# A change to a kernel

A Trainium2 kernel in raw Bass. Each change is traced through the code before it is run; then its result is given, and at the end why.

## The inputs

From the reference program:

~~~python
kernel_name = 'mk_decoder_preln_d2_seqx_r4_65a980'
~~~

The reference program's inputs, by name, type and shape:

~~~text
x: float32 [32, 128, 256]
ctx_1024: float32 [32, 128, 256]
mask_SxS2_bk0: bool [128, 128]
L0_attn_Wqkv: float32 [256, 768]
L0_attn_bqkv: float32 [768]
L0_attn_Wout: float32 [256, 256]
L0_attn_bout: float32 [256]
L0_xattn_Wq: float32 [256, 256]
L0_xattn_bq: float32 [256]
L0_xattn_Wk: float32 [256, 256]
L0_xattn_bk: float32 [256]
L0_xattn_Wv: float32 [256, 256]
L0_xattn_bv: float32 [256]
L0_xattn_We: float32 [256, 512]
L0_xattn_be: float32 [256]
L0_ffn_gate_W: float32 [8, 256]
L0_ffn_gate_b: float32 [8]
L0_ffn_wi_W: float32 [1024, 256]
L0_ffn_wi_b: float32 [1024]
L0_ffn_wo_W: float32 [256, 1024]
L0_ffn_wo_b: float32 [256]
L0_ffn_lora_A: float32 [8, 4, 256]
L0_ffn_lora_B: float32 [8, 1024, 4]
L1_attn_W_query: float32 [16, 256, 16]
L1_attn_W_key: float32 [16, 256, 16]
L1_attn_W_val: float32 [16, 256, 16]
L1_attn_W_out: float32 [16, 16, 256]
L1_xattn_wq: float32 [256, 256]
L1_xattn_bq: float32 [256]
L1_xattn_wk: float32 [256, 256]
L1_xattn_bk: float32 [256]
L1_xattn_wv: float32 [256, 256]
L1_xattn_bv: float32 [256]
L1_xattn_wo: float32 [256, 256]
L1_xattn_bo: float32 [256]
L1_ffn_W_fc: float32 [1024, 256]
L1_ffn_ln_w: float32 [1024]
L1_ffn_ln_b: float32 [1024]
L1_ffn_W_proj: float32 [256, 1024]
~~~

## The kernel

This version passes the check below. Parts that the changes do not touch are left out, as marked.

~~~python
import numpy as np
import concourse.bass as bass
from concourse import mybir
from contextlib import ExitStack
FP32 = mybir.dt.float32
F32R = mybir.dt.float32r
BF16 = mybir.dt.bfloat16
U8 = mybir.dt.uint8
U32 = mybir.dt.uint32
ALU = mybir.AluOpType
ACT = mybir.ActivationFunctionType
AXX = mybir.AxisListType.X
P = 128
NB = 32
D = 256
KC = D // P
# ... lines 17 to 19 left out
H, DH = 16, 16
QH = 4
HV = 2
NQ = H // QH
STEPS = PAIR * NQ
# ... lines 25 to 31 left out
X_SEQS = 4
X_LOADS = NB // X_SEQS
MASKED = -4.0e9
def at_least(eng, sem, value):
    if not isinstance(value, int) or value > 0:
        eng.wait_ge(sem, value)
# ... lines 38 to 44 left out
class Names:
    def __init__(self, nc, ctx, stage, before=None):
        self.nc, self.ctx, self.stage, self.before = nc, ctx, stage, before
        self.sem_ctx, self.sems = ExitStack(), []
    def sb(self, name, shape, dt=FP32):
        return self.ctx.enter_context(self.nc.sbuf_tensor(f"{self.stage}_{name}", shape, dt))
    def ps(self, name):
        return self.ctx.enter_context(self.nc.psum_tensor(f"{self.stage}_{name}", [P, 512], FP32))
    def sem(self, name):
        handle = self.sem_ctx.enter_context(self.nc.semaphore(f"{self.stage}_{name}"))
        self.sems.append(handle)
        return handle
# ... lines 57 to 64 left out
def three_pass(pe, out, w_hi, w_lo, m_hi, m_lo, chunks, begins=True, ends=True):
    last = None
    for k in range(chunks):
        for n, (w, m) in enumerate(((w_hi, m_hi), (w_lo, m_hi), (w_hi, m_lo))):
            last = pe.matmul(out, w(k), m(k), start=(begins and k == 0 and n == 0), stop=(ends and k == chunks - 1 and n == 2))
    return last
class Constants:
    def __init__(self, nm, a):
# ... lines 73 to 78 left out
        self.loaded, self.ready, self.set_ok = nm.sem("consts_loaded"), nm.sem("consts_ready"), nm.sem("consts_set")
    def load(self, sp):
        for k, src in self.from_dram.items():
            sp.dma_start(self.tiles[k][:], src).then_inc(self.loaded, 16)
# ... lines 83 to 88 left out
    def prepare(self, dve):
# ... lines 90 to 92 left out
        dve.tensor_scalar(tiles["neg_ident_b"][:], tiles["ident"][:], -1.0, None, ALU.mult).then_inc(self.ready, 1)
def fill(pe, consts, bank, n):
    for _ in range(n):
        pe.matmul(bank[:, 0:P], consts["ones"][:], consts["ones"][:], start=True, stop=True, skip_group_check=True)
class GroupNorm:
    def __init__(self, sems, stage, x_res, consts, buffers, on_act=False):
        self.x_res, self.minus_half, self.eps = x_res, consts["minus_half"], consts["ln_eps"]
        self.ident = consts["ident"]
        self.stats, self.moments, self.mark, self.var_eps, self.rstd, self.xn, self.hi, self.lo, self.offset = buffers
        self.minus_one = consts["minus_one"]
        self.link, self.var_ok, self.rstd_ok, self.xn_ok, self.full, self.hi_ok, self.lo_ok = (
            sems.sem(f"{stage}_{n}") for n in ("ln_link", "var_ok", "rstd_ok", "xn_ok", "pt_full", "pt_hi", "pt_lo"))
        if on_act:
            self.offset_ok, self.minus_ok = sems.sem(f"{stage}_offset_ok"), sems.sem(f"{stage}_minus_ok")
    @staticmethod
    def buffers(nm, parity):
        return [nm.sb(f"{name}{parity}", shape, dt) for name, shape, dt in (
            ("stats", [P, PAIR, 6], FP32), ("moments", [P, PAIR, 2], FP32), ("ln_mark", [P, 1], FP32),
            ("var_eps", [P, PAIR], FP32), ("rstd", [P, PAIR], FP32), ("xn", [P, PAIR, D], FP32),
            ("xT_hi", [P, KC, TOK], F32R), ("xT_lo", [P, KC, TOK], F32R), ("offset", [P, PAIR], FP32))]
    def x(self, w, b):
        return self.x_res[:, w * PAIR + b, :] if isinstance(w, int) else \
            self.x_res[:, bass.ds(w * PAIR + b, 1), :].rearrange("p b d -> p (b d)")
    def x_group(self, w):
        return self.x_res[:, w * PAIR:(w + 1) * PAIR, :] if isinstance(w, int) else \
            self.x_res[:, bass.ds(w * PAIR, PAIR), :]
# ... lines 119 to 156 left out
    def act_high(self, act, w, bank, hi=None):
        act.wait_ge(self.full, w + 1)
        act.activation((self.hi if hi is None else hi)[:], chunked(bank), ACT.Copy).then_inc(self.hi_ok, 1)
# ... lines 160 to 163 left out
class Context:
    def __init__(self, sems, stage, ctx_dram, tiles):
        self.dram, self.tiles = ctx_dram, tiles
        self.loaded = [sems.sem(f"{stage}_cx_in{i}") for i in range(2)]
    def load(self, sp, w, parity):
        src = self.dram[:, w * PAIR:(w + 1) * PAIR, :] if isinstance(w, int) else self.dram[:, bass.ds(w * PAIR, PAIR), :]
        sp.dma_start(self.tiles[parity][:], src).then_inc(self.loaded[parity], 16)
    def act_high(self, act, w, parity, hi):
        act.wait_ge(self.loaded[parity], 16 * ((w // 2) + 1) if isinstance(w, int) else cx_count(w, parity))
        return act.activation(hi[:], self.tiles[parity][:], ACT.Copy)
    def pool_low(self, pool, parity, hi, lo):
        return pool.tensor_tensor(lo[:], self.tiles[parity][:], f32(hi[:]), ALU.subtract)
    def load_first(self, sp):
        for w in range(2):
            self.load(sp, w, w)
    def load_rest(self, sp, transposed):
        with sp.Fori(1, NG // 2) as i:
            for parity in range(2):
                sp.wait_ge(transposed, i * 2 + parity - 1)
                self.load(sp, i * 2 + parity, parity)
# ... lines 184 to 193 left out
class SplitWeights:
    def __init__(self, sems, stage):
        self.w_in, self.hi_ok, self.w_ok = (sems.sem(f"{stage}_{n}") for n in ("w_in", "w_hi_ok", "w_ok"))
        self.of, self.loads, self.pieces = stage, [], []
        self.first = NG - 2
    def load(self, sp):
        for dst, src in self.loads:
            sp.dma_start(dst, src).then_inc(self.w_in, 16)
    def wait_in(self, eng):
        eng.wait_ge(self.w_in, 16 * len(self.loads))
# ... lines 204 to 207 left out
    def high(self, act, i):
        raw, hi, _ = self.pieces[i]
        act.activation(hi, raw, ACT.Copy).then_inc(self.hi_ok, 1)
    def dve_piece(self, dve, i):
        raw, hi, lo = self.pieces[i]
        dve.wait_ge(self.hi_ok, i + 1)
        dve.tensor_tensor(lo, raw, f32(hi), ALU.subtract).then_inc(self.w_ok, 1)
    def prepare_act(self, act):
        for i in range(len(self.pieces)):
            self.act_piece(act, i)
    def prepare_dve(self, dve):
        for i in range(len(self.pieces)):
            self.dve_piece(dve, i)
# ... lines 221 to 223 left out
    def dve_slot(self, dve, slot, banks):
        if 1 <= slot <= len(self.pieces):
            self.dve_piece(dve, slot - 1)
# ... lines 227 to 233 left out
class AttentionWeights(SplitWeights):
    def __init__(self, sems, stage, arena, w_dram, rows, rope=False):
        super().__init__(sems, stage)
        self.w_dram, self.rows, self.rope = w_dram, rows, rope
        self.hi, self.lo = arena.sb([P, KC, 4 * D], F32R), arena.sb([P, KC, 4 * D], F32R)
        self.bias_cols = self.v_cols = self.row_o = self.q_mul = None
        if rows:
            self.bias_cols, self.v_cols, self.row_o = arena.sb([P, 4]), arena.sb([P, KC]), arena.sb([P, PAIR, D])
            self.q_mul = arena.sb([P, TOK])
        if rope:
            self.w_fold, self.w_ahead = sems.sem(f"{stage}_w_fold"), [sems.sem(f"{stage}_w_ahead{k}") for k in range(KC)]
# ... lines 245 to 250 left out
    def arrange(self, nm=None, turned=None):
        self.loads = [(self.raw[:, :, n * D:n * D + src.shape[2]], src) for n, src in self.w_dram]
        self.ahead = []
        into = {"bias_cols": self.bias_cols, "v_cols": self.v_cols, "row_o": self.row_o, "q_mul": self.q_mul}
        if self.rope:
            self.turned, self.bias_turned = turned, nm.sb("bias_turned", [P, 4])
            into.update({"w_turned": self.turned, "bias_turned": self.bias_turned})
# ... lines 258 to 264 stand in the diff
            self.ahead[0] += [rows[n] for n in first if self.rows[n][0] != "w_turned"]
            self.loads = [(dst[:, :, 2 * D:], src[:, :, 2 * D:])] + self.loads[1:len(self.w_dram)] + \
                [rows[n] for n in range(len(rows)) if n not in first]
        halves = [(k, slice(n * 2 * D, (n + 1) * 2 * D)) for n in range(2) for k in range(KC)]
        self.pieces = [(self.raw[:, k, cols], self.hi[:, k, cols], self.lo[:, k, cols]) for k, cols in halves]
    def load_ahead(self, sp):
        for k in range(KC):
            for dst, src in self.ahead[k]:
                sp.dma_start(dst, src).then_inc(self.w_ahead[k], 16)
    def fold(self, dve, turn_sign):
        new = self.raw[:, :, 0:2 * D].rearrange("p k (h e) -> p k h e", e=DH)
        turned = self.turned[:].rearrange("p k (h e) -> p k h e", e=DH)
        for k in range(KC):
            dve.wait_ge(self.w_ahead[k], 16 * len(self.ahead[k]))
            if k == 0:
                dve.scalar_tensor_tensor(self.bias_cols[:], self.bias_turned[:], turn_sign, self.bias_cols[:],
# ... lines 281 to 290 left out
class RoutedWeights(SplitWeights):
# ... lines 292 to 318 left out
    def dve_piece(self, dve, i):
        if self.pieces[i][2] is not None:
            if i < KC:
                dve.wait_ge(self.hi_ok, i + 1)
                dve.tensor_tensor(self.gate_parts[:, i, GA:], self.pieces[i][0][:, F:], f32(self.gate_parts[:, i, 0:GA]),
                                  ALU.subtract)
            super().dve_piece(dve, i)
            return
        low = slice(E * R, 2 * E * R)
        dve.wait_ge(self.hi_ok, i + 1)
        dve.tensor_tensor(self.b_parts[low, :], self.b[low, :], f32(self.b_parts[low, :]), ALU.subtract).then_inc(self.w_ok, 1)
class EntangledWeights(SplitWeights):
    def __init__(self, sems, stage, arena, a):
# ... lines 332 to 335 left out
        self.folded = sems.sem(f"{stage}_folded")
        self.first = NG - 1
        self.loads = [(self.raw[:, :, n * D:(n + 1) * D], a[f"L0_xattn_{k}"]) for n, k in enumerate(("Wq", "Wk", "Weq", "Wek", "Wv"))]
# ... lines 339 to 358 left out
    def split_high(self, act, banks, part):
        src, cols = self.parts(banks)[part]
        act.activation(self.hi[:, :, cols], src, ACT.Copy).then_inc(self.hi_ok, 1)
    def split_low(self, dve, banks, part):
        src, cols = self.parts(banks)[part]
        dve.wait_ge(self.hi_ok, part + 1)
# ... lines 365 to 376 left out
    def act_slot(self, act, slot, banks):
# ... lines 378 to 380 left out
        if slot in (STEPS - 3, STEPS):
            part = 1 if slot < STEPS else 2
            act.wait_ge(self.folded, part)
            self.split_high(act, banks, part)
# ... lines 385 to 393 left out
class TernaryWeights(SplitWeights):
    def __init__(self, sems, stage, arena, a, ones):
# ... lines 396 to 401 left out
        self.total_ok, self.level_ok, self.below_ok, self.quant_ok = (
            sems.sem(f"{stage}_{n}") for n in ("total_ok", "level_ok", "below_ok", "quant_ok"))
        self.loads = [(self.raw[0][:], a["L1_ffn_W_fc"]), (self.raw[1][:], a["L1_ffn_W_proj"]),
                      (self.gain[:], a["L1_ffn_ln_w"]), (self.offset[:], a["L1_ffn_ln_b"])]
    def stage(self, nm):
        self.first = NG - 5
# ... lines 408 to 411 left out
    def act_slot(self, act, slot, banks):
        if slot % 2 == 0 and slot // 2 < len(self.pieces):
            self.act_piece(act, slot // 2)
        if slot == (NG - self.first) * STEPS + 2:
# ... lines 416 to 453 left out
    def dve_slot(self, dve, slot, banks):
# ... lines 455 to 457 left out
        elif rest == 0 and 0 <= n < 2 * len(self.pieces):
            self.quantise(dve, n // 2, n % 2 == 1)
class AttentionLayer:
    def __init__(self, norm, wt, context=None, mask_dram=None, rope=False, k_bias=False, vo_bias=False):
        self.norm, self.wt, self.context, self.mask_dram = norm, wt, context, mask_dram
        self.cross, self.rope, self.k_bias, self.vo_bias = context is not None, rope, k_bias, vo_bias
        self.scaled_q = rope or self.cross
        self.xT_hi, self.xT_lo = [norm.hi, norm.hi], [norm.lo, norm.lo]
        self.kvT_hi, self.kvT_lo = self.xT_hi, self.xT_lo
def attention_stage(nc, name, before, layers, next_norm, consts, following, spare, raw=None, next_context=None, next_two=False,
                    x_dram=None, constants=None):
    nm = Names(nc, ExitStack(), name, before)
    sb, sem = nm.sb, nm.sem
    ident, ident_b, neg_ident_b, head_mask = (consts[k] for k in ("ident", "ident_b", "neg_ident_b", "head_mask"))
    N = NG * len(layers)
    first, second = layers[0], layers[1] if len(layers) > 1 else None
    rope, cross = first.rope, any(lay.cross for lay in layers)
    biased_layer = [lay for lay in layers if lay.vo_bias][0]
    probs = sb("probs", [P, STEPS, QH * P])
    if x_dram is not None:
        first.wt.stage(nm, probs[:, 0:KC, :])
# ... lines 479 to 482 left out
    if not first.cross:
        first.xT_hi[1], first.xT_lo[1] = sb("xT_hi_odd", [P, KC, TOK], F32R), sb("xT_lo_odd", [P, KC, TOK], F32R)
# ... lines 485 to 500 left out
    S2 = banks[0:NQ]
    S1 = banks[0:NQ - 1] + banks[NQ:]
    AV, FA, FB = nm.ps("AV"), nm.ps("FA"), nm.ps("FB")
    def next_banks():
        return FB, S1[NQ - 1], S1[0]
    if cross:
        crossed = [lay for lay in layers if lay.cross][0]
        mask_link = sem("mask_link")
        cx, cx_in = crossed.context.tiles, crossed.context.loaded
        cT_hi = spare.sb([P, KC, TOK], F32R)
        cT_lo = spare.sb([P, KC, TOK], F32R)
        mask_u8 = sb("mask_u8", [P, P], U8)
        keep = sb("keep", [P, P])
        any_kept = sb("any_kept", [P, 1])
        add_mask32 = sb("add_mask32", [P, P])
        add_mask = sb("add_mask", [P, QH, P], BF16)
        shifts = sb("shifts", [P, 4, QH, P], BF16)
# ... lines 518 to 524 stand in the diff
    q_full, q_taken, qhi_ok, qmhi_ok, qmlo_ok = (sem(n) for n in ("q_full", "q_taken", "qhi_ok", "qmhi_ok", "qmlo_ok"))
    km_ok = sem("km_ok")
    k_full, k_taken, khi_ok, klo_ok = (sem(n) for n in ("k_full", "k_taken", "khi_ok", "klo_ok"))
    v_full, v_free, out_full, out_free = sem("v_full"), sem("v_free"), sem("out_full"), sem("out_free")
    s1_full, max_ok, s2_full, exp_ok, av_full = (sem(n) for n in ("s1_full", "max_ok", "s2_full", "exp_ok", "av_full"))
    raw_ok, turned, inv_ok, otok_ok, back, ohi_ok, olo_ok = (
        sem(n) for n in ("raw_ok", "turned", "inv_ok", "otok_ok", "back", "ohi_ok", "olo_ok"))
# ... lines 532 to 534 left out
        for G in range(-2, 3):
# ... lines 536 to 543 left out
    def at(w):
        n = min(max(w // NG, 0), len(layers) - 1) if isinstance(w, int) else in_loop[0]
        return layers[n], w - n * NG
    def inside(w):
        return not isinstance(w, int) or 0 <= w < N
    def normed_here(w):
        return not isinstance(w, int) or (1 if x_dram is None else 0) <= w < N
    def is_first(w):
        return isinstance(w, int) and w == 0
    def of_next(w, n=0):
        return isinstance(w, int) and w == N + n and (n == 0 or next_two)
    def last_of(G):
        return isinstance(G, int) and G + 1 == N
    def at_first(G, n):
        return isinstance(G, int) and G == n
# ... lines 559 to 566 left out
    def slot_of(G, slot):
        since = G - (N - NG) - following.first if isinstance(G, int) else -1
        return since * STEPS + slot if since >= 0 else None
    def second_piece(G, b):
        return (G - 1) * PAIR + b if second is not None and isinstance(G, int) and G in (1, 2) else None
    with nc.Block() as block:
        @block.sync
# ... lines 574 to 580 stand in the diff
                    sp.dma_start(first.norm.x_res[:, part, :], x_dram[:, part, :]).then_inc(landed, 16)
                    if n == 0:
                        constants.load(sp)
                        first.wt.load_ahead(sp)
                first.wt.load(sp)
                for n in range(1, X_LOADS):
                    load_x(n)
                following.load(sp)
                next_context.load_first(sp)
            if second is not None:
                sp.dma_start(mask_u8[:], second.mask_dram).then_inc(mask_in, 16)
                second.wt.load(sp)
                second.context.load_first(sp)
                sp.wait_ge(second.wt.w_ok, len(second.wt.pieces))
                following.load(sp)
                second.context.load_rest(sp, ctx_full)
        @block.gpsimd
        def _(pool):
            for i in range(2):
                pool.memset(v_pad[i][:], 1.0).then_inc(zeroed, 1)
            if x_dram is not None:
                pool.wait_ge(constants.set_ok, 1)
            def add_bias(w):
                lay, n = at(w)
                pool.wait_ge(lay.norm.xn_ok, n + 1)
                if isinstance(n, int) and n == 0:
# ... lines 607 to 620 left out
            def half(G, b, parity):
                if inside(G) and at(G)[0].cross:
                    shift_step(G, b, NQ - 1)
                if b == 0 and inside(G) and at(G)[0].vo_bias:
# ... lines 625 to 627 left out
                if x_dram is not None and b == 1 and at_first(G, -1):
                    first.norm.pool_rstd(pool, 2)
                    first.norm.pool_offset(pool, 2)
                if b == 1 and inside(G + 4) and not (x_dram is not None and at_first(G, -2)):
                    lay, n = at(G + 4)
                    lay.norm.pool_rstd(pool, n)
                    if x_dram is not None:
                        lay.norm.pool_offset(pool, n)
                for n in range(1 + next_two):
                    if b == 0 and of_next(G + 3, n):
                        next_norm.pool_rstd(pool, n)
                if inside(G + b) and at(G + b)[0].cross:
                    for j in range(NQ - 1):
                        shift_step(G + b, 1 - b, j)
            def group(G, parity):
                if at_first(G, -2):
                    if x_dram is not None:
                        first.norm.pool_rstd(pool, 0)
                    first.norm.pool_rstd(pool, 1)
# ... lines 647 to 651 left out
        def _(act):
            if x_dram is None:
                first.wt.wait_in(act)
            def exp_step(G, b, j):
# ... lines 656 to 658 left out
                act.activation(probs[:, b * NQ + j, :], S2[j][:], ACT.Exp, scale=DH ** -0.5).then_inc(exp_ok, 1)
# ... lines 660 to 667 left out
            def plain_q(w):
# ... lines 669 to 671 left out
                act.activation(q32[:], chunked(FA), ACT.Copy).then_inc(q_taken, 1)
# ... lines 673 to 681 left out
            def high_k(w, par):
                act.wait_ge(k_taken if rope else k_full, w + 1)
                at_least(act, s2_full, (w - 1) * STEPS)
                lay = at(w)[0]
                if rope:
                    last = act.activation(k_hi[par][:], k32[:], ACT.Copy)
                elif lay.k_bias:
                    for c in range(KC):
                        last = act.activation(k_hi[par][:, c, :], FB[:, c * TOK:(c + 1) * TOK], ACT.Identity,
                                              bias=lay.wt.bias_cols[:, KC + c:KC + c + 1])
# ... lines 692 to 699 left out
            def take_v(w, par):
                act.wait_ge(v_full, w + 1)
                at_least(act, av_full, (w - 1) * STEPS)
                if is_first(w):
# ... lines 704 to 708 left out
            def second_weights(G, b):
                if second_piece(G, b) is not None:
                    second.wt.act_piece(act, second_piece(G, b))
            def takes_v(w):
                return x_dram is not None or at(w)[0].cross
            def first_half(G, parity):
# ... lines 715 to 720 stand in the diff
                        masked_q(G + 1, odd, 1)
                    else:
                        high_k(G + 1, odd)
# ... lines 724 to 738 stand in the diff
                    masked_k(0, odd, 1)
                    if takes_v(0):
                        take_v(0, odd)
                elif inside(G + 1):
                    if takes_v(G + 1):
                        take_v(G + 1, odd)
# ... lines 745 to 749 left out
                if inside(G + 1) and takes_v(G + 1) and not at_first(G, -1):
                    high_q(G + 1)
                piece(G, 2)
                if inside(G + 1) and not at_first(G, -1):
# ... lines 754 to 758 left out
            def second_half(G, parity):
# ... lines 760 to 763 left out
                if rope and inside(G + 1) and not at_first(G, -1):
                    masked_k(G + 1, odd, 1)
                if inside(G + 2) and not at(G + 2)[0].scaled_q:
                    plain_q(G + 2)
                for j in range(NQ):
                    if inside(G):
                        exp_step(G, 1, j)
                    if j == 1 and inside(G + 2) and at(G + 2)[0].cross:
                        act.wait_ge(ctx_full, at(G + 2)[1] + 1)
# ... lines 773 to 783 left out
                if x_dram is not None and inside(G + 3) and not at_first(G, -2):
                    first.norm.act_normalise(act, G + 3)
                piece(G, 7)
                second_weights(G, 1)
            def group(G, parity):
                if cross and at_first(G, 0):
                    act.wait_ge(setup_pe, 1)
                    for b in range(PAIR):
                        last = act.activation(crossed.wt.q_mul[:, b * P:(b + 1) * P], AV[:, 0:P], ACT.Copy)
                    last.then_inc(setup, 1)
                first_half(G, parity)
                second_half(G, parity)
            schedule(act, group)
        @block.vector
        def _(dve):
            def moments_of(w):
# ... lines 800 to 807 stand in the diff
                    dve.wait_ge(first.norm.link, n * LN_LINKS)
                    dve.wait_ge(first.norm.offset_ok, n - 2)
                lay.norm.dve_moments(dve, n)
            def normalise_x(w):
                lay, n = at(w)
                lay.norm.dve_normalise(dve, n)
            if x_dram is not None:
                constants.set(dve)
                moments_of(0)
                constants.prepare(dve)
            else:
                first.wt.wait_in(dve)
            def masks():
                dve.wait_ge(mask_in, 16)
                dve.tensor_copy(keep[:], mask_u8[:]).then_inc(mask_link, 1)
                dve.wait_ge(mask_link, 1)
                dve.tensor_reduce(any_kept[:], keep[:], AXX, ALU.max).then_inc(mask_link, 1)
                dve.tensor_scalar(add_mask32[:], keep[:], -1.0, -MASKED, ALU.add, ALU.mult).then_inc(mask_link, 1)
                dve.wait_ge(mask_link, 3)
                dve.tensor_scalar(add_mask32[:], add_mask32[:], any_kept[:], None, ALU.mult).then_inc(mask_link, 1)
                dve.wait_ge(mask_link, 4)
                for h in range(QH):
                    last = dve.tensor_copy(add_mask[:, h, :], add_mask32[:])
                last.then_inc(mask_link, 1)
            def max_step(G, b, j):
# ... lines 833 to 835 left out
                dve.tensor_reduce((cross_max if at(G)[0].cross else row_max)[:, j, :], S1[j][:].rearrange("p (h k) -> p h k", h=QH),
                                  AXX, ALU.max).then_inc(max_ok, 1)
            def normalise(B):
                dve.wait_ge(turned, B + 1)
                rows = AV[:].rearrange("p (h e) -> p h e", h=H)
                dve.reciprocal(inv_den[:], rows[:, :, DH:DH + 1]).then_inc(inv_ok, 1)
                at_least(dve, back, B)
                dve.wait_ge(inv_ok, B + 1)
                dve.tensor_tensor(o_tok[:], rows[:, :, 0:DH], inv_den[:].to_broadcast([P, H, DH]), ALU.mult).then_inc(otok_ok, 1)
# ... lines 845 to 847 left out
            def scaled(dst, wt, bank, first_col, taken):
                for c in range(KC):
                    last = dve.scalar_tensor_tensor(dst[:, c], bank[:, c * TOK:(c + 1) * TOK],
                                                    wt.bias_cols[:, first_col + c:first_col + c + 1], wt.q_mul[:],
                                                    op0=ALU.add, op1=ALU.mult)
                last.then_inc(taken, 1)
            def scaled_query(w):
                lay, n = at(w)
                dve.wait_ge(q_full, w + 1)
                if lay.cross and isinstance(n, int) and n == 0:
# ... lines 858 to 860 left out
                scaled(q32, lay.wt, FA, 0, q_taken)
            def scaled_key(w):
# ... lines 863 to 865 left out
                scaled(k32, at(w)[0].wt, FB, KC, k_taken)
# ... lines 867 to 871 left out
            def take_v(w, par):
                dve.wait_ge(v_full, w + 1)
                at_least(dve, av_full, (w - 1) * STEPS)
                if is_first(w):
                    dve.wait_ge(zeroed, 2)
                dve.tensor_copy(v_pad[par][:, :, :, 0:DH], per_head(FB, DH)).then_inc(v_free, 1)
            def low_k(w, par):
                dve.wait_ge(khi_ok, w + 1)
                at_least(dve, s2_full, (w - 1) * STEPS)
                lay = at(w)[0]
                if lay.k_bias:
                    for c in range(KC):
                        last = dve.scalar_tensor_tensor(k_lo[par][:, c, :], FB[:, c * TOK:(c + 1) * TOK],
                                                        lay.wt.bias_cols[:, KC + c:KC + c + 1], f32(k_hi[par][:, c, :]),
# ... lines 886 to 889 left out
            def add_output(G):
                dve.wait_ge(out_full, G + 1)
                lay, n = at(G)
# ... lines 893 to 895 left out
                dve.tensor_tensor(x, x, FA[:].rearrange("p (b d) -> p b d", b=PAIR), ALU.add).then_inc(out_free, 1)
# ... lines 897 to 904 left out
            def second_weights(G, b):
                if second_piece(G, b) is not None:
                    second.wt.dve_piece(dve, second_piece(G, b))
            def maxima(G, b, B, seq):
                if inside(G):
                    max_step(G, b, 0)
                if not isinstance(B, int) or 0 <= B < N * PAIR:
# ... lines 912 to 915 left out
            def first_half(G, parity):
# ... lines 917 to 919 left out
                piece(G, 0)
                if x_dram is None and at_first(G, -1):
                    low_k(0, odd)
                    first.norm.dve_low(dve, 1, FA, first.xT_hi[parity], first.xT_lo[parity])
                    moments_of(2)
                    for v in range(HV):
                        low_q(0, odd, v)
# ... lines 927 to 932 stand in the diff
                        low_k(G + 1, odd)
                        low_q(G + 1, odd, 1)
                for n in range(1 + next_two):
                    if of_next(G + 3, n):
                        dve.wait_ge(out_free, N - NG + n + 1)
                        next_norm.dve_moments(dve, n)
                if inside(G - 1):
                    normalise((G - 1) * PAIR + 1)
                piece(G, 1)
                if rope and inside(G + 1):
                    low_q(G + 1, odd, 1)
                if normed_here(G + 2) and not (x_dram is None and at_first(G, -1)):
# ... lines 945 to 952 stand in the diff
                if last_of(G):
                    next_norm.dve_low(dve, 0, FA)
                piece(G, 2)
                maxima(G, 1, (G - 1) * PAIR + 1, 1)
                piece(G, 3)
                second_weights(G, 0)
            def second_half(G, parity):
                odd = 1 - parity
                if inside(G):
                    max_step(G, 1, NQ - 1)
                if second is not None and at_first(G, NG - 2):
                    value_bias(S1[NQ - 1])
# ... lines 965 to 974 stand in the diff
                    normalise_x(1)
                early = inside(G + 2) and at(G + 2)[0].cross
                if early and inside(G + 3):
                    normalise_x(G + 3)
                if inside(G):
                    normalise(G * PAIR)
# ... lines 981 to 983 left out
                if early:
                    dve.wait_ge(ctx_hi, at(G + 2)[1] + 1)
                    dve.tensor_tensor(cT_lo[:], chunked(FB), f32(cT_hi[:]), ALU.subtract).then_inc(ctx_lo, 1)
                if x_dram is None and inside(G + 3) and not at_first(G, -2) and not early:
                    normalise_x(G + 3)
                if inside(G + 4) and not at_first(G, -2) and not early:
                    moments_of(G + 4)
                if of_next(G + 3):
                    next_norm.dve_normalise(dve, 0)
                if of_next(G + 2, 1):
                    next_norm.dve_normalise(dve, 1)
# ... lines 995 to 997 left out
                if not at_first(G, -1):
# ... lines 999 to 1001 left out
            def group(G, parity):
                if at_first(G, -2):
                    if x_dram is not None:
                        normalise_x(0)
                        first.wt.fold(dve, consts["turn_sign"][:])
# ... lines 1007 to 1011 left out
                if first.vo_bias and at_first(G, -1):
# ... lines 1013 to 1015 left out
        def _(pe):
# ... lines 1017 to 1021 left out
            def s2_pass(b, j, par, c, n):
# ... lines 1023 to 1025 left out
                pe.matmul(S2[j][:, c * HV * P:(c + 1) * HV * P], k[par][strip, c, tok],
                          q[par][strip, c, b].rearrange("p h t -> p (h t)"), start=(c == 0 and n == 0), stop=False,
                          skip_group_check=True)
            def maximum_scores(G, b):
                masked = at(G)[0].cross
                if second is not None and at_first(G, NG - 1) and b == 0:
                    pe.wait_ge(vo_added, PAIR)
                if at_first(G, N - 4) and b == 1:
# ... lines 1034 to 1059 left out
            def shift_scores(G, b):
                made, n = at(G)[0].cross, at(G)[1]
                for j in range(NQ):
# ... lines 1063 to 1066 left out
                    for h in range(QH):
                        part = S2[j][:, h * P:(h + 1) * P]
                        if made:
                            last = pe.matmul(part, shifts[:, j, h, :], ident_b[:], start=False, stop=h == QH - 1,
                                             skip_group_check=True)
                        else:
                            last = pe.matmul(part, row_max[:, j, h:h + 1].to_broadcast([P, P]), neg_ident_b[:],
# ... lines 1074 to 1102 left out
            def transposes(w):
                lay, n = at(w)
                at_least(pe, out_free, w - 3)
                at_least(pe, q_taken, w)
                lay.norm.pe_transpose(pe, n, FA)
            def next_transposes():
                pe.wait_ge(out_free, N - 2)
                next_norm.pe_transpose(pe, 0, FA)
            def context_transposes(w, par):
                n = at(w)[1]
                at_least(pe, v_free, w)
                pe.wait_ge(cx_in[par], 16 * ((n // 2) + 1) if isinstance(n, int) else cx_count(n, par))
# ... lines 1115 to 1119 left out
            def queries(w, par):
                lay, n = at(w)
                pe.wait_ge(lay.norm.lo_ok, n + 1)
                if isinstance(n, int) and n == 0:
                    lay.wt.wait_split(pe, KC)
                project(FA, lay.wt, WQ, lay.xT_hi[par], lay.xT_lo[par]).then_inc(q_full, 1)
            def keys(w, par):
                lay, n = at(w)
                if lay.cross:
# ... lines 1129 to 1132 left out
            def values(w, par):
                lay, n = at(w)
                pe.wait_ge(k_free, w + 1)
                if isinstance(n, int) and n == 0:
# ... lines 1137 to 1146 left out
            def value_bias(bank):
                wt = biased_layer.wt
                wt.wait_in(pe)
                for k in range(KC):
                    for n, part in enumerate((wt.hi, wt.lo)):
                        last = pe.matmul(bank[:, 0:D], wt.v_cols[:, k:k + 1].to_broadcast([P, P]), f32(part[:, k, WO]),
                                         start=(k == 0 and n == 0), stop=(k == KC - 1 and n == 1))
                last.then_inc(vo_full, 1)
            def output(G):
                wt = at(G)[0].wt
                pe.wait_ge(olo_ok, (G + 1) * PAIR)
                pe.wait_ge(q_taken, min(G + 4, N) if isinstance(G, int) else G + 4)
                if isinstance(G, int) and G + 3 >= N:
                    pe.wait_ge(out_free, G)
                if last_of(G + 1):
                    pe.wait_ge(next_norm.lo_ok, 1)
                for b in range(PAIR):
                    last = three_pass(pe, FA[:, b * D:(b + 1) * D], lambda k: o_hi[:, b, k, :],
                                      lambda k: o_lo[:, b, k, :], lambda k: wt.hi[:, k, WO],
                                      lambda k: wt.lo[:, k, WO], KC)
                last.then_inc(out_full, 1)
            def piece(G, slot):
                if slot_of(G, slot) is not None:
                    free = (v_free, N), (max_ok, step(G, slot // NQ, NQ)), (exp_ok, N * STEPS - 3)
# ... lines 1171 to 1190 stand in the diff
                if inside(G + 1):
                    values(G + 1, odd)
                if inside(G):
                    maximum_scores(G, 1)
                if inside(G - 1):
# ... lines 1196 to 1202 stand in the diff
                    if at_first(G, 0):
                        pe.wait_ge(setup if cross else vo_added, 1 if cross else PAIR)
                    weighted_values(G, 0, parity)
                piece(G, 3)
            def second_half(G, parity):
                late = inside(G) and at(G)[0].cross
                if inside(G):
                    scores(G, 1, parity)
                    turn(G * PAIR)
                if second is not None and at_first(G, NG - 2):
# ... lines 1213 to 1216 left out
                turned_context = inside(G + 2) and at(G + 2)[0].cross
                if late and turned_context:
# ... lines 1219 to 1221 left out
                if not late and turned_context:
# ... lines 1223 to 1233 left out
                if first.vo_bias and at_first(G, -1):
                    value_bias(AV)
                if cross and at_first(G, -1):
                    allowed_rows()
                if inside(G):
                    weighted_values(G, 1, parity)
                piece(G, 7)
            def group(G, parity):
                first_half(G, parity)
# ... lines 1243 to 1249 stand in the diff
    nm.end()
    return nm
class Normed:
    def __init__(self, nm, norm, next_norm, bank):
        self.norm, self.next, self.bank, self.lo_ok = norm, next_norm, bank, norm.lo_ok
        self.hi, self.lo = [norm.hi, nm.sb("xT_hi_odd", [P, KC, TOK], F32R)], [norm.lo, nm.sb("xT_lo_odd", [P, KC, TOK], F32R)]
    def own(self, w):
        return not isinstance(w, int) or 0 < w + 1 < NG
    def of_next(self, w):
        return self.next is not None and isinstance(w, int) and w + 1 == NG
    def pe_transpose(self, pe, w):
# ... lines 1261 to 1264 left out
        elif self.of_next(w):
            self.next.pe_transpose(pe, 0, self.bank)
    def act_high(self, act, w, parity, used, per_group=1):
        if self.own(w):
            at_least(act, used, w * per_group)
            self.norm.act_high(act, w + 1, self.bank, self.hi[1 - parity])
        elif self.of_next(w):
            self.next.act_high(act, 0, self.bank)
    def dve_low(self, dve, w, parity):
        if self.own(w):
            self.norm.dve_low(dve, w + 1, self.bank, self.hi[1 - parity], self.lo[1 - parity])
        elif self.of_next(w):
# ... lines 1277 to 1287 left out
def next_pieces(w, following):
    if not isinstance(w, int) or following is None or w < NG - 5:
        return range(0)
    return range(min(w - NG + 5, len(following.pieces)), min(w - NG + 6, len(following.pieces)))
def takes_moments(w):
    return not isinstance(w, int) or 1 < w + 2 < NG
def has_norm(w):
    return not isinstance(w, int) or 1 < w + 2 < NG
def starts(w):
    return isinstance(w, int) and w == 0
def first_of_next(w):
    return isinstance(w, int) and w + 2 == NG
def second_of_next(w):
    return isinstance(w, int) and w + 1 == NG
def in_stage(w):
    return not isinstance(w, int) or 0 <= w < NG
def after_last(w):
    return isinstance(w, int) and w == NG
def entangled_stage(nc, name, before, norm, next_norm, consts, context, wt, following, front):
    nm = Names(nc, ExitStack(), name, before)
    sb, sem = nm.sb, nm.sem
    PT, ENT, VT, VTOK, SC, PP, OUT = (nm.ps(n) for n in ("PT", "ENT", "VT", "VTOK", "SC", "PP", "OUT"))
    ln = Normed(nm, norm, next_norm, PT)
# ... lines 1311 to 1319 left out
    c_hi, c_lo = sem("c_hi"), sem("c_lo")
    ent_full, ent_ok, vt_full, vt_ok = sem("ent_full"), sem("ent_ok"), sem("vt_full"), sem("vt_ok")
    vtok_full, vtok_ok, sc_full, top_ok, shift_ok = (sem(n) for n in ("vtok_full", "vtok_ok", "sc_full", "top_ok", "shift_ok"))
    exp_ok, inv_ok, pp_full, pp_ok, out_full, out_ok = (sem(n) for n in ("exp_ok", "inv_ok", "pp_full", "pp_ok", "out_full", "out_ok"))
    with nc.Block() as block:
        @block.sync
        def _(sp):
            following.load(sp)
            context.load_rest(sp, c_lo)
        @block.gpsimd
        def _(pool):
            def window(w, parity):
                if has_norm(w):
                    norm.pool_rstd(pool, w + 2)
                if first_of_next(w):
                    next_norm.pool_rstd(pool, 0)
                if second_of_next(w):
                    next_norm.pool_rstd(pool, 1)
# ... lines 1338 to 1344 left out
        def _(act):
            def window(w, parity):
# ... lines 1347 to 1356 left out
                ln.act_high(act, w, parity, vt_full)
                if in_stage(w + 1):
                    at_least(act, vt_full, w)
                    context.act_high(act, w + 1, 1 - parity, cT_hi[1 - parity]).then_inc(c_hi, 1)
# ... lines 1361 to 1385 left out
        def _(dve):
            def window(w, parity):
# ... lines 1388 to 1398 left out
                if first_of_next(w):
                    dve.wait_ge(out_ok, 1)
                    next_norm.dve_moments(dve, 0)
                if second_of_next(w):
                    dve.wait_ge(out_ok, 2)
                    next_norm.dve_moments(dve, 1)
# ... lines 1405 to 1407 left out
                if first_of_next(w):
                    next_norm.dve_normalise(dve, 0)
                if second_of_next(w):
                    next_norm.dve_normalise(dve, 1)
# ... lines 1412 to 1420 left out
                for i in next_pieces(w, following):
                    following.dve_piece(dve, i)
            windows(dve, window)
        @block.tensor
        def _(pe):
            def window(w, parity):
# ... lines 1427 to 1434 left out
                if after_last(w):
                    following.wait_split(pe)
                    pe.wait_ge(next_norm.lo_ok, 1)
                    front.pe_gate(pe, 0, next_norm.hi, next_norm.lo)
                if not starts(w):
                    ln.pe_transpose(pe, w)
                if in_stage(w):
                    hi, lo, chi, clo = ln.hi[parity], ln.lo[parity], cT_hi[parity], cT_lo[parity]
                    if isinstance(w, int) and w == 0:
# ... lines 1444 to 1457 left out
                if in_stage(w - 1):
                    pe.wait_ge(exp_ok, w)
                    at_least(pe, pp_ok, w - 1)
                    for b in range(PAIR):
                        last = pe.transpose(PP[:, b * P:(b + 1) * P], probs[:, b, :], consts["ident"][:])
# ... lines 1463 to 1481 left out
                if in_stage(w):
                    pe.wait_ge(vt_ok, w + 1)
                    at_least(pe, vtok_ok, w)
                    for b in range(PAIR):
                        for c in range(KC):
                            last = pe.transpose(VTOK[:, b * D + c * P:b * D + (c + 1) * P],
                                                vT[:, c, b * P:(b + 1) * P], consts["ident"][:])
# ... lines 1489 to 1492 left out
class RoutedFront:
    LINKS = 11
    def __init__(self, nm, wt, ident):
        ER = E * R
        sb, sem = nm.sb, nm.sem
        self.wt, self.ident, self.RT = wt, ident, nm.ps("RT")
# ... lines 1499 to 1506 left out
        self.gate_full, self.gated_ok, self.rt_full, self.link, self.low_ok, self.lt_full, self.lt_ok = (
            sem(n) for n in ("gate_full", "gated_ok", "rt_full", "link", "low_ok", "lt_full", "lt_ok"))
# ... lines 1509 to 1562 left out
def routed_stage(nc, name, before, norm, next_norm, consts, wt, front, following):
    FC = F // P
    nm = Names(nc, ExitStack(), name, before)
    sb, sem = nm.sb, nm.sem
# ... lines 1567 to 1575 left out
    biased = sem("biased")
    hb_full, relu_ok, hhi_ok, hlo_ok, out_full, out_ok = (sem(n) for n in ("hb_full", "relu_ok", "hhi_ok", "hlo_ok", "out_full", "out_ok"))
    HALVES = FC // 2
    with nc.Block() as block:
        @block.sync
        def _(sp):
            following.load(sp)
        @block.gpsimd
        def _(pool):
# ... lines 1585 to 1596 left out
        def _(act):
# ... lines 1598 to 1623 left out
        def _(dve):
# ... lines 1625 to 1653 left out
        def _(pe):
# ... lines 1655 to 1695 left out
def ternary_stage(nc, name, before, norm, consts, wt, out_dram, spare, gain_dram, next_norm=None):
# ... lines 1697 to 1700 left out
    sb, sem = nm.sb, nm.sem
# ... lines 1702 to 1715 left out
    gain_in, sums_full, sums_ok, biased = sem("gain_in"), sem("sums_full"), sem("sums_ok"), sem("biased")
    hb_full, gelu_ok, hs_link, hvar_ok, hrstd_ok, scaled_ok = (
        sem(n) for n in ("hb_full", "gelu_ok", "hs_link", "hvar_ok", "hrstd_ok", "scaled_ok"))
    zt_full, yhi_ok, ylo_ok, out_full, centred_ok, out_ok, stored = (
        sem(n) for n in ("zt_full", "yhi_ok", "ylo_ok", "out_full", "centred_ok", "out_ok", "stored"))
# ... lines 1721 to 1725 left out
    with nc.Block() as block:
        @block.sync
        def _(sp):
            sp.dma_start(gain_row[:], gain_dram).then_inc(gain_in, 16)
            def store(w):
                sp.wait_ge(out_ok, w + 1)
                dst = out_dram[:, w * PAIR:(w + 1) * PAIR, :] if isinstance(w, int) else \
                    out_dram[:, bass.ds(w * PAIR, PAIR), :]
                sp.dma_start(dst, norm.x_group(w)).then_inc(stored, 16)
            with sp.Fori(0, NG) as w:
                store(w)
            sp.wait_ge(stored, 16 * NG)
        @block.gpsimd
        def _(pool):
# ... lines 1740 to 1753 left out
            def window(w, parity):
# ... lines 1755 to 1762 left out
                if in_stage(w):
# ... lines 1764 to 1767 left out
                    pool.tensor_tensor(h_var[:], h_moments[parity][:, :, 1], consts["ln_eps"][:], ALU.add).then_inc(hvar_ok, 1)
                    pool.wait_ge(hvar_ok, w + 1)
                    pool.tensor_tensor(h_rstd[parity][:], h_var[:], consts["minus_half"][:], ALU.pow).then_inc(hrstd_ok, 1)
# ... lines 1771 to 1773 left out
        def _(act):
# ... lines 1775 to 1801 left out
        def _(dve):
# ... lines 1803 to 1855 left out
        def _(pe):
# ... lines 1857 to 1881 left out
            def contract(w, parts, parity):
# ... lines 1883 to 1886 left out
                for k in range(2 * parts[0], 2 * parts[-1] + 2):
                    part = k // 2
                    if k % 2 == 0:
                        pe.wait_ge(ylo_ok, w * PARTS + part + 1)
# ... lines 1891 to 1929 left out
def decoder(nc, a, out):
    with ExitStack() as ctx:
        nm = Names(nc, ctx, "all")
        x_res = nm.sb("x_res", [P, NB, D])
        constants = Constants(nm, a)
        consts = constants.tiles
# ... lines 1936 to 1957 left out
        done = attention_stage(nc, "a0", None, first_layer, norms[1], consts, L0_xattn, spare(), next_context=contexts[0], next_two=True,
                               x_dram=a["x"], constants=constants)
# ... lines 1960 to 2039 left out
~~~

## The check

Each version is built for the chip and then run in the instruction-level simulator with its race detector on. The run must end, and the outputs must be finite and agree with the reference within bounds. A version can fail by a data race, a semaphore race, a deadlock, NaN or inf, wrong values, a read of memory that it has not written, or a refusal by the build. The simulator fills memory that was never written with NaN and refuses most reads of bytes that still belong to an earlier tile.

## Change 1, to the kernel above

~~~diff
--- before.py
+++ after.py
@@ -258,7 +258,7 @@
         self.loads += [(into[k][:], src) for k, src in self.rows]
         if self.rope:
             dst, src = self.loads[0]
-            first = [n for n, (k, _) in enumerate(self.rows) if k in ("w_turned", "bias_cols", "bias_turned")]
+            first = [n for n, (k, _) in enumerate(self.rows) if k in ("w_turned", "bias_cols", "bias_turned", "q_mul")]
             rows = self.loads[len(self.w_dram):]
             turned_src = [src for k, src in self.rows if k == "w_turned"][0]
             self.ahead = [[(dst[:, k, 0:2 * D], src[:, k, 0:2 * D]), (self.turned[:, k, :], turned_src[:, k, :])] for k in range(KC)]
@@ -518,7 +518,8 @@
         cross_max = sb("cross_max", [P, 4, QH])
         ctx_full, ctx_hi, ctx_lo, shift_ok = sem("ctx_full"), sem("ctx_hi"), sem("ctx_lo"), sem("shift_ok")
         crossed.kvT_hi, crossed.kvT_lo = [cT_hi, cT_hi], [cT_lo, cT_lo]
-    x_first, x_second, x_rest, mask_in = (sem(n) if (n == "mask_in") == cross else None for n in ("x_first", "x_second", "x_rest", "mask_in"))
+    x_first, x_second, x_third, x_fourth, x_rest, mask_in = (
+        sem(n) if (n == "mask_in") == cross else None for n in ("x_first", "x_second", "x_third", "x_fourth", "x_rest", "mask_in"))
     zeroed, setup, setup_pe = sem("zeroed"), sem("setup"), sem("setup_pe")
     vo_full, vo_added = sem("vo_full"), sem("vo_added")
     biased = sem("biased")
@@ -574,7 +575,8 @@
         def _(sp):
             def load_x(n):
                 part = slice(n * X_SEQS, (n + 1) * X_SEQS)
-                sp.dma_start(first.norm.x_res[:, part, :], x_dram[:, part, :]).then_inc(x_rest, 16)
+                landed = x_third if n == 1 else x_fourth if n == 2 else x_rest
+                sp.dma_start(first.norm.x_res[:, part, :], x_dram[:, part, :]).then_inc(landed, 16)
             if x_dram is not None:
                 for n, landed in enumerate((x_first, x_second)):
                     part = slice(n * PAIR, (n + 1) * PAIR)
@@ -715,6 +717,15 @@
                 odd = 1 - parity
                 if inside(G - 1):
                     raw_heads((G - 1) * PAIR + 1)
+                if normed_here(G + 2):
+                    lay, n = at(G + 2)
+                    lay.norm.act_high(act, n, FA, lay.xT_hi[parity])
+                    if x_dram is not None and is_first(G + 2):
+                        first.wt.prepare_act(act)
+                        first.wt.wait_in(act)
+                        act.wait_ge(constants.ready, 1)
+                if last_of(G):
+                    next_norm.act_high(act, 0, FA)
                 piece(G, 0)
                 if inside(G + 1):
                     if rope:
@@ -724,15 +735,6 @@
                 for j in range(NQ):
                     if inside(G):
                         exp_step(G, 0, j)
-                    if j == 1 and normed_here(G + 2):
-                        lay, n = at(G + 2)
-                        lay.norm.act_high(act, n, FA, lay.xT_hi[parity])
-                        if x_dram is not None and is_first(G + 2):
-                            first.wt.prepare_act(act)
-                            first.wt.wait_in(act)
-                            act.wait_ge(constants.ready, 1)
-                    if j == 1 and last_of(G):
-                        next_norm.act_high(act, 0, FA)
                 if at_first(G, -1):
                     high_q(0)
                     masked_k(0, odd, 0)
@@ -800,8 +802,10 @@
                 lay, n = at(w)
                 if x_dram is not None and isinstance(w, int) and w < 2:
                     dve.wait_ge(x_first if w == 0 else x_second, 16)
+                elif x_dram is not None and isinstance(w, int) and w < 6:
+                    dve.wait_ge(x_third if w < 4 else x_fourth, 16)
                 elif x_dram is not None and isinstance(w, int):
-                    dve.wait_ge(x_rest, 16 * (X_LOADS - 1))
+                    dve.wait_ge(x_rest, 16 * (X_LOADS - 3))
                 if lay is not first:
                     dve.wait_ge(out_free, n + 1)
                 if x_dram is not None and (not isinstance(n, int) or n > 2):
@@ -927,6 +931,10 @@
                 elif inside(G + 1):
                     if rope:
                         scaled_key(G + 1)
+                        if at_first(G, -1):
+                            for i in range(KC, 2 * KC):
+                                first.wt.dve_piece(dve, i)
+                            first.wt.wait_in(dve)
                         low_q(G + 1, odd, 0)
                     else:
                         low_q(G + 1, odd, 0)
@@ -945,8 +953,8 @@
                     lay, n = at(G + 2)
                     lay.norm.dve_low(dve, n, FA, lay.xT_hi[parity], lay.xT_lo[parity])
                     if x_dram is not None and is_first(G + 2):
-                        first.wt.prepare_dve(dve)
-                        first.wt.wait_in(dve)
+                        for i in range(KC):
+                            first.wt.dve_piece(dve, i)
                         moments_of(1)
                     if x_dram is not None and at_first(G, -1):
                         moments_of(2)
@@ -965,10 +973,10 @@
                 piece(G, 4)
                 if x_dram is None and inside(G + 1) and not at(G + 1)[0].cross:
                     take_v(G + 1, odd)
+                if cross and at_first(G, -1):
+                    masks()
                 if at_first(G, -1):
                     maxima(0, 0, -PAIR, 0)
-                if cross and at_first(G, -1):
-                    masks()
                 if inside(G + 2) and at(G + 2)[0].scaled_q:
                     scaled_query(G + 2)
                 if x_dram is not None and at_first(G, -2):
@@ -1171,20 +1179,17 @@
                     following.pe_slot(pe, slot_of(G, slot), next_banks(), free)
             def first_half(G, parity):
                 odd = 1 - parity
-                late = inside(G) and at(G)[0].cross
+                if normed_here(G + 2):
+                    transposes(G + 2)
+                if last_of(G):
+                    next_transposes()
                 if inside(G):
                     scores(G, 0, parity)
                 if inside(G - 1):
                     turn((G - 1) * PAIR + 1)
                 piece(G, 0)
-                if late and normed_here(G + 2):
-                    transposes(G + 2)
                 if inside(G):
                     shift_scores(G, 0)
-                if not late and normed_here(G + 2):
-                    transposes(G + 2)
-                if last_of(G):
-                    next_transposes()
                 piece(G, 1)
                 if x_dram is None and at_first(G, -1):
                     fill(pe, consts, S2[0], 3)
@@ -1196,7 +1201,7 @@
                     turn_back((G - 1) * PAIR + 1)
                 piece(G, 2)
                 if at_first(G, -2):
-                    fill(pe, consts, S2[0], 11 if x_dram is not None else 5)
+                    fill(pe, consts, S2[0], 17 if x_dram is not None else 5)
                 if inside(G + 2):
                     queries(G + 2, parity)
                 if inside(G):
@@ -1243,7 +1248,7 @@
                 second_half(G, parity)
             if x_dram is not None:
                 pe.wait_ge(constants.set_ok, 1)
-                fill(pe, consts, S2[0], 22)
+                fill(pe, consts, S2[0], 13)
                 pe.wait_ge(constants.ready, 1)
             schedule(pe, group)
             fill(pe, consts, S2[3], 4)
~~~

### Trace

1. Hunks in order.
 (a) `first` gains "q_mul": its row moves from `loads` (`w_in`) to `ahead[0]` (`w_ahead[0]`).
 (b) New semaphores `x_third`, `x_fourth`.
 (c) `load_x` picks the semaphore by n.
 (d) ACT: `act_high(G+2)`, the first-window preparation and `next_norm.act_high` move from the exp loop to the top of `first_half`; they touch FA and `xT_hi`.
 (e) DVE `moments_of` waits on the new semaphores.
 (f) DVE: weight pieces 2, 3 and `wait_in` move to group -1 after `scaled_key(0)`.
 (g) DVE: only pieces 0, 1 remain in group -2.
 (h) `masks()` precedes `maxima(0, 0, -PAIR, 0)`.
 (i) PE: `transposes(G + 2)` and `next_transposes()` move to the top of `first_half`.
 (j) Fill counts 11 to 17 and 22 to 13 on S2[0].

2. q_mul. Does every reader still follow its DMA? `self.ahead[0] += [rows[n] for n in first if self.rows[n][0] != "w_turned"]` adds it once, and `if n not in first` drops it from `loads`, so it is loaded once. `load_ahead` increments `w_ahead[0]` by 16 per transfer. `fold` waits `16 * len(self.ahead[k])`, which grows with the list, so the full total is awaited. That matters because the Trainium skill's DMA page says an intermediate count proves nothing. `fold` runs on DVE in group -2, before `scaled_query(0)` and `scaled_key(0)`, the DVE readers through `wt.q_mul`. `bias_cols` was already in `ahead`. Closed by the `fold` wait.

3. x loads. X_SEQS = 4 and X_LOADS = 8; with PAIR = 2, load n covers windows 2n and 2n+1. n = 1 gives windows 2, 3 on `x_third`; n = 2 gives 4, 5 on `x_fourth`; n = 3..7 is five loads on `x_rest`, maximum 80. The waits are `x_third if w < 4 else x_fourth` at 16, and `16 * (X_LOADS - 3)` = 80. These agree.
 Does a symbolic window escape the waits? `for G in range(-2, 3)` gives integer groups up to 2. G = -1 takes moments 2 and 3, G = 0 takes 4, G = 1 takes 5, and G = 2 takes 6, which waits 80. Later windows follow on the same DVE queue, so all loads have landed. Normalisation by ACT is downstream of the moments through the norm's semaphores. No reader is left uncovered.

4. New semaphores exist only when `(n == "mask_in") == cross` holds, so for non-cross stages. Both uses are guarded by `x_dram is not None`, and the x_dram stage a0 waits on `x_first` under the same condition. Five names unpack from a tuple now six long with `mask_in`: `x_first, x_second, x_third, x_fourth, x_rest, mask_in` on both sides; six and six. Two more semaphores is a small growth.

5. PE transposes into FA at the top of group G, w = G+2. Who last used FA? `output(G)` waits `q_taken` at G+4 and, for the last, `next_norm.lo_ok`, which places `output(G-1)` in group G after the queries. So FA sees transposes, queries, output, in that order, each group. `at_least(pe, out_free, w - 3)` is G-1, which means outputs 0..G-2 are added; `output(G-2)` is the one of group G-1. `q_taken` at w = G+2 covers queries(G+1). Example G = 5, w = 7: out_free 4, q_taken 7. Both uses are released before the overwrite. The moved lines carry their waits along inside the function.

6. Can the earlier wait make a cycle? transposes(G+2) needs `xn_ok`. In a0 this is ACT `act_normalise(act, G + 3)` at the end of the previous group; elsewhere it is `normalise_x(G + 3)` in the previous DVE second half. That DVE half needs `turned` from `turn(G*PAIR)` of the previous PE group. `scaled_query`/`plain_q` for queries(G+1) is also in the previous second half. The exact place of `add_output` is left out. Printed facts place its input in the previous PE group, and nothing printed ties it to scores(G,0). DVE may do `max_step` for (G,0) in the previous half, but that reads S1, fed by `maximum_scores` and not by `scores`.

7. ACT at the top: `raw_heads((G-1)*PAIR+1)`, then `act_high` waiting `full`. PE issues transposes first in the group and needs only earlier ACT work. Then PE's `turn((G-1)*PAIR+1)` needs `raw_heads`, which precedes `act_high`. `exp_step(G,0,j)` comes later on both sides. No cycle.
 Group -2: nothing runs in the exp loop there, and `inside(-1)` is false, so the order is effectively unchanged. Group -1 in a0: transposes(1) needs `normalise_x(1)` and q_taken 1, both in group -2 on DVE.

8. Does `act_high` overwrite `xT_hi[parity]` still in use? Window G shares it. Its last matmuls, values(G), are issued in group G-1 (`values(G + 1, odd)`). `full` comes from a later PE transpose; the skill's TensorE page states that matmuls complete in program order, so they are finished. For a cross layer the one buffer serves queries only; queries(G+1) was in group G-1, while keys and values use cT. DVE's read in `dve_low` precedes `lo_ok`, which those queries waited on. FA reads by ACT and then DVE are ordered by `hi_ok`, so no bank collision.

9. `next_transposes` at G = N-1 waits out_free N-2, hence through output(N-3), issued in group N-2. The next norm's window 0 was normalised at `of_next(G + 3)`, G = N-3. `output(N-2)` waits `next_norm.lo_ok` before FA is overwritten. Closed there.

10. Weight pieces. `halves` lists n = 0, k = 0, 1 (Q and K columns), then n = 1. Pieces 0, 1 bring `w_ok` to 2; queries(0) uses `wait_split(pe, KC)`. Keys use columns in the same half. values(0) needs the V columns: its `n == 0` branch body is left out, and so is `wait_split`, so its count cannot be read. Since queries(0) may already run after two pieces, V needs its own wait, and a branch for exactly that window stands there.
 Could DVE deadlock? Pieces 2, 3 follow `scaled_key(0)`, which waits for keys(0), not for values; `values` waits `k_free`, which does not precede the pieces by need. `hi_ok` 3, 4 come from ACT's `prepare_act` in group -2, which still runs all four. No cycle.

11. Rows formerly guarded by DVE's early `wait_in`: v_cols is read by PE after its own `wt.wait_in(pe)`; row_o belongs to the value bias, handled in group -1 after the second half begins, following the moved `wait_in`. `value_bias(AV)` also follows values(0) on PE. Raw's memory and its possible aliases are left out; the first `exp_step` write of `probs` is in group 0, after scores of window 0.

12. `masks()` and `maxima` share DVE and touch different tiles; `masks` waits `mask_in` and its own links, whose five increments are unchanged. The mask DMA is the first on that stage's queue. Moving it earlier cannot wait on a PE step. Fill counts only alter idle matmuls into S2[0], each with `start=True`, before any score is read; `ones` follows `set_ok`.

13. Weighing. No fault appears in printed lines. The riskiest new access is values(0) reading V weights whose low parts are now written later; the `n == 0` wait is hidden. Next is ACT's earlier write of `xT_hi`, closed by `act.wait_ge(self.full, w + 1)`. A deadlock through hidden DVE placement is the residual risk. The forecast is a pass.

Verdict before the run: it passes the check (chance of passing: 82 in 100).

### Result

The version passed the check. It also gave the right result on a Trainium2 chip.

## Why change 1 passed

A near version failed with a data race:

~~~text
RaceCondition: Single-core race (core 0)
READ(all_odd_weights) without proper synchronization with prior op WRITE(all_odd_weights) that updates all_a0_w_in to 80, but this READ only waited on all_a0_w_in >= 0. The prior op is SDMA packets on HWDGE queue of SP (qSPDynamicHW) engines 0,1,2,3,4,5,6,7,8,9,10,11,12,13,14,15 (#15 on engine 0).
Prior Instruction I-67 :  SP DMACopy out=[dt.float32@all_odd_weights_set+518:[[1284, 128], [1, 256]]] in=[dt.float32@in_emb_set:[[256, 128], [1, 256]]] queue=qSPDynamicHW mode=Copy oob_is_err=True cce_op=AluOpType.bypass single_packet=False ant_dge_precooked=True  update:S[all_a0_w_in]+=16
[cut]
~~~

From that version to this one:

~~~diff
--- before.py
+++ after.py
@@ -259,5 +259,5 @@
         if self.rope:
             dst, src = self.loads[0]
-            first = [n for n, (k, _) in enumerate(self.rows) if k in ("w_turned", "bias_cols", "bias_turned")]
+            first = [n for n, (k, _) in enumerate(self.rows) if k in ("w_turned", "bias_cols", "bias_turned", "q_mul")]
             rows = self.loads[len(self.w_dram):]
             turned_src = [src for k, src in self.rows if k == "w_turned"][0]
~~~

The easiest place to break is `q_mul`. `scaled_query(0)` runs on DVE in the second half of group -2 and reads `wt.q_mul[:]`; `scaled_key(0)` reads it in group -1. The edit moves `first.wt.wait_in(dve)` from group -2 to a place after `scaled_key`, so neither read now has a `w_in` wait before it. The line that replaces it is `first = [n for n, (k, _) in enumerate(self.rows) if k in ("w_turned", "bias_cols", "bias_turned", "q_mul")]`: the load goes into `ahead[0]`, and `fold` waits `16 * len(self.ahead[k])` on `w_ahead[0]` before either read.

The near version lacks only that name. Its message reports a DMA of 128 by 256 float32 that raises `all_a0_w_in` to 80, and a read that waited only for 0. `q_mul` is `[P, TOK]`; the scaled reads are the likely readers, since the message does not print the reader's instruction. In the kernel before the change, `first.wt.wait_in(dve)` in group -2 protected them. The rule comes from the code and the message; the DMA page adds that only the full increment means the data landed.

The trace in hindsight. The forecast was right. Step 2 decided it: `q_mul` is covered by the wait in `fold`, before `scaled_query(0)`, though it does not connect this with the moved `wait_in`.

Step 4, "Five names unpack": six names do. Step 5, "for the last, `next_norm.lo_ok`": `last_of(G + 1)` holds at G = N-2, so it is `output(N-2)`, as step 9 says.

Steps 6, 10 and 11 rest partly on left-out lines: the place of `add_output`, the wait before `values(0)`, the staging in `probs`. The pass settles those doubts for the simulator, and the chip run gave the right result. Step 13 ranks `values(0)` as riskiest; the near version, which differs only in that name, shows the fault at the load of `q_mul`.

To carry over. When a wait on a shared load semaphore is moved later on an engine, list every load it covered and each read now ahead of it, and check that each such load is awaited in full through another semaphore.
